# A change to a kernel

A Trainium2 kernel in raw Bass. Each change is traced through the code before it is run; then its result is given, and at the end why.

## The inputs

From the reference program:

~~~python
kernel_name = 'mk_adj_ffn_d1_adj_r2_54eb05'
~~~

The reference program's inputs, by name, type and shape:

~~~text
x: float32 [1354, 256]
adj: float32 [1354, 1354]
L0_gnn_Wq: float32 [256, 2048]
L0_gnn_Wk: float32 [256, 2048]
L0_gnn_Wv: float32 [256, 2048]
L0_gnn_Wout: float32 [2048, 256]
L0_ffn_Wg: float32 [256, 8]
L0_ffn_bg: float32 [8]
L0_ffn_W1: float32 [8, 256, 1024]
L0_ffn_b1: float32 [8, 1024]
L0_ffn_W2: float32 [8, 1024, 256]
L0_ffn_b2: float32 [8, 256]
~~~

## The kernel

This version passes the check below. Parts that the changes do not touch are left out, as marked.

~~~python
from contextlib import ExitStack
import concourse.bass as bass
from concourse import mybir
ALU = mybir.AluOpType
ACT = mybir.ActivationFunctionType
AX = mybir.AxisListType
F32 = mybir.dt.float32
F16 = mybir.dt.float16
I32 = mybir.dt.int32
U32 = mybir.dt.uint32
P = 128
N = 1354
D = 256
H = 8
E = 8
FF = 1024
DT = D // P
FT = FF // P
T = (N + P - 1) // P
TAIL = N - (T - 1) * P
TP = T // 2
NP = T * P
BLOCKS = (2 * N + E * (P - 1)) // P
WIN = N // 8 + 2
PAD = 16
# ... lines 26 to 31 left out
EPS = 1e-5
S_X = 2.0 ** 8
S_W = 2.0 ** 9
S_Q = 2.0 ** 5
S_V = 2.0 ** 8
S_P = 2.0 ** 12
# ... lines 38 to 40 left out
S_ACC = S_P * S_V
S_G = 2.0 ** 10
assert BLOCKS == 4 * QUADS + 1
MASKED = -1.0e6
class Map:
    def __init__(self, arena):
        self.arena, self.at = arena, 0
    def take(self, cols, dt):
        size = 4 if dt in (F32, I32, U32) else 2
        view = self.arena[:, self.at // 2:(self.at + cols * size) // 2]
        self.at += cols * size
        return view if dt == F16 else view.bitcast(dt)
def build(nc, x, adj, Wq, Wk, Wv, Wout, Wg, bg, W1, b1, W2, b2, out, w_split, yn_rows, mix):
    with ExitStack() as ctx:
        def sb(name, shape, dt):
            return ctx.enter_context(nc.sbuf_tensor(name, shape, dt))
        def sem(name):
            return ctx.enter_context(nc.semaphore(name))
        ARENA = 198528 // 2
        arena = sb("arena", [P, ARENA], F16)
        acc = sb("acc", [P, T, D], F32)
# ... lines 62 to 64 left out
        zero = sb("zero", [P, 1], F32)
# ... lines 66 to 72 left out
        act_dummy = sb("act_dummy", [P, 1], F32)
        recip = sb("recip", [P, 1], F32)
        norm = sb("norm", [P, 1], F32)
        stats = sb("stats", [P, T, 6], F32)
        meanvar = sb("meanvar", [P, T, 2], F32)
        std = sb("std", [P, T], F32)
        rstd = sb("rstd", [P, T], F32)
        m = Map(arena)
        wqkv = [m.take(2 * DT * H * D, F16).rearrange("p (s f n) -> p s f n", s=2, f=DT) for _ in range(3)]
# ... lines 82 to 88 left out
        m2.at = at_q
# ... lines 90 to 93 left out
        bias = m.take(T * N, F32).rearrange("p (t n) -> p t n", n=N)
        logits = m.take(N, F32)
        prob = m.take(NP, F32)
        probT = m.take(2 * NP, F16).rearrange("p (s n) -> p s n", s=2)
        at_stage = m.at
        stage = m.take(3 * 1024, F32).rearrange("p (s n) -> p s n", s=3)
# ... lines 100 to 105 stand in the diff
        w1_s = [we[:, :, 2048 * s:2048 * (s + 1)].rearrange("p e (f n) -> p e f n", f=DT) for s in range(2)]
        w2_s = [we[:, :, 4096 + 2048 * s:4096 + 2048 * (s + 1)].rearrange("p e (f n) -> p e f n", f=FT)
                for s in range(2)]
        f_x = f.take(T * 2 * D, F16)
        ynT = f_x.rearrange("p (t s f n) -> p t s f n", t=T, s=2, f=DT)
        xb = f_x[:, 0:XR * 2 * D].rearrange("p (j n) -> p j n", j=XR)
        yb = f_x[:, XR * 2 * D:(XR + YR) * 2 * D].bitcast(F32).rearrange("p (j d) -> p j d", j=YR)
        yn = f.take(T * D, F32).rearrange("p (t d) -> p t d", d=D)
        ynsp = f.take(T * 2 * D, F16).rearrange("p (t s d) -> p t s d", s=2, d=D)
        b2bc = f.take(E * D, F32).rearrange("p (e d) -> p e d", d=D)
        f2 = Map(arena)
        f2.at = f.at
        hid = f.take(FF, F32)
        hT = f.take(2 * FF, F16).rearrange("p (s f n) -> p s f n", s=2, f=FT)
        xT = f.take(2 * D, F16).rearrange("p (s f n) -> p s f n", s=2, f=DT)
        row_hot = f2.take(2 * T * P, F16).rearrange("p (k t n) -> p k t n", k=2, t=T)
        assert f2.at <= f.at
        block_hot = f.take(2 * T * BLOCKS, F16).rearrange("p (k t j) -> p k t j", k=2, t=T)
        block_id = f.take(2 * T * BLOCKS, F16).rearrange("p (k t j) -> p k t j", k=2, t=T)
        f.at = max(f.at, at_stage)
        wg_sb = f.take(DT * E, F32).rearrange("p (f e) -> p f e", f=DT)
        wg_s = f.take(2 * DT * E, F16).rearrange("p (s f e) -> p s f e", s=2, f=DT)
        bgbc = f.take(E, F32)
        rowok = f.take(T * E, F32).rearrange("p (t e) -> p t e", e=E)
        chosen = f.take((T + 1) * E, F16).rearrange("p (t e) -> p t e", e=E)
        tri = f.take(P, F16)
        ones = f.take(P, F16)
        onesr = f.take(E, F32)
        iota_i = f.take(P, I32)
        iota_f = f.take(P, F32)
# ... lines 136 to 138 left out
        ids = f.take(T + 1, F32)
        glog = f.take(T * E, F32).rearrange("p (t e) -> p t e", e=E)
# ... lines 141 to 151 stand in the diff
        rowf = f.take(2 * T, F32).rearrange("p (k t) -> p k t", k=2)
        blockf = f.take(2 * T, F32).rearrange("p (k t) -> p k t", k=2)
        gate = f.take(2 * T, F32).rearrange("p (k t) -> p k t", k=2)
        gate_s = f.take(2 * 2 * T, F16).rearrange("p (s k t) -> p s k t", s=2, k=2)
# ... lines 156 to 163 left out
        block_gate = f.take(2 * 2 * T * BLOCKS, F16).rearrange("p (s k t j) -> p s k t j", s=2, k=2, t=T)
        spare = f.take(BLOCKS, F32)
        token = f.take(BLOCKS, U32)
        slot_gate = f.take(BLOCKS, F32)
# ... lines 168 to 171 left out
        assert f.at <= 2 * ARENA, f.at
        ps = ctx.enter_context(nc.psum_tensor("ps", [P, 8, 512], F32))
        flat = ps[:, :, :].rearrange("p b n -> p (b n)")
# ... lines 175 to 194 stand in the diff
            jcmp_ready jexp_ready jmin_ready block_expert_ready route_ints route_consts
# ... lines 196 to 201 stand in the diff
        assert N // 8 == 169 and N % 8 == 2
        PAIR = (4, 6, 2, 0) * 3 + (2, 0, 4)
        def pair(k):
            b = PAIR[k]
            return ps[:, b:b + 2, :].rearrange("p b (j n) -> p (b j) n", j=2)
        def group_io(k, part, c0):
# ... lines 208 to 212 left out
            return rows[:, 4 * (q % 2):4 * (q % 2) + 4, :], pair(k)[:, :, 0:WIN], S_Q / (S_X * S_W)
        def col(buf, t):
            return buf[:, bass.ds(t, 1)]
        def sl(buf, t):
# ... lines 217 to 223 stand in the diff
            return [eng.snap((word // E ** u) % E, min_val=0, max_val=E - 1) for u in range(5)]
        def token_rows(dram, view):
            left = N + P - NP
            return ((dram[0:NP, :].rearrange("(t p) d -> p t d", p=P), view), (dram[NP:N + P, :], view[0:left, 0, :]))
        block = ctx.enter_context(nc.Block())
        @block.sync
        def _(sp):
            sp.wait_ge(s["x_tail_zero"], 1)
# ... lines 232 to 251 stand in the diff
            def expert_weights(e):
                for q in range(4):
                    sp.wait_ge(s["stage_free"], e * 4 + q + 1)
                    if q < 2:
                        src = W1r[bass.ds(e * D + q * P, P), :]
                        dst = stage[:, q % 2, :]
                    else:
                        src = W2r[bass.ds(e * FF + (q - 2) * 512, 512), :].rearrange("(f p) n -> p f n", p=P)
# ... lines 260 to 267 stand in the diff
            with sp.Fori(1, H) as h:
                wout(h)
                expert_weights(h)
            sp.wait_ge(s["piece_stored"], 16 * 4 * E)
            sp.dma_start(wg_sb, Wg.rearrange("(f p) e -> p f e", p=P)).then_inc(s["gate_in"], 16)
            sp.dma_start(bgbc, bg.partition_broadcast(P)).then_inc(s["gate_in"], 16)
            def expert_in(e):
                sp.dma_start(we[:, e, :].rearrange("p (k n) -> p k n", k=4), w_split[e * P:(e + 1) * P, :, :]).then_inc(expert_loaded[e], 16)
            def experts_in(es):
                for e in es:
                    sp.wait_ge(expert_loaded[e], 16)
                    sp.sem_inc(s["experts_ready"], 1)
            sp.wait_ge(s["proj_done"], GROUPS * H)
            for e in range(4):
                expert_in(e)
            experts_in(range(4))
            sp.wait_ge(s["acc_done"], T * H + 1)
            sp.dma_start(b2bc, b2.partition_broadcast(P)).then_inc(s["b2_loaded"], 16)
            expert_in(4)
            expert_in(5)
            sp.wait_ge(s["ynsp_lo"], T)
            for rows, view in token_rows(yn_rows, ynsp.rearrange("p t s d -> p t (s d)")):
                sp.dma_start(rows, view).then_inc(s["yn_stored"], 16)
            expert_in(6)
            sp.wait_ge(s["base_ready"], 1)
            for rows, view in token_rows(mix, acc[:, :, :]):
                sp.dma_start(rows, view).then_inc(s["base_stored"], 16)
            expert_in(7)
            experts_in(range(4, E))
            sp.wait_ge(s["mixed"], 16 * BLOCKS)
            sp.dma_start(out[:, :], mix[0:N, :]).then_inc(s["out_stored"], 16)
            sp.wait_ge(s["out_stored"], 16)
        @block.gpsimd
        def _(pool):
# ... lines 302 to 306 left out
            pool.wait_ge(s["consts_ready"], 2)
            gp.tensor_scalar(ident16[:], ident[:], 1.0, None, ALU.mult).then_inc(s["consts_ready"], 1)
# ... lines 309 to 314 stand in the diff
                pool.wait_ge(adj_in[k], 16)
                for t in range(a, b):
                    row = bias[:, t, :]
                    gp.tensor_scalar(masked, row, 0.0, HALF * MASKED, ALU.is_equal, ALU.mult).then_inc(s["masks_made"], 1)
                    pool.wait_ge(s["masks_made"], t + 2)
                    gp.tensor_tensor(row, row, masked, ALU.add).then_inc(s["masks_ready"], 1)
# ... lines 321 to 323 left out
            with pool.Fori(0, E) as e:
                for q in range(4):
# ... lines 326 to 328 left out
                    gp.tensor_tensor(src, src, wscale[:].to_broadcast([P, 1024]), ALU.mult).then_inc(s["piece_scaled"], 1)
# ... lines 330 to 369 left out
            for j in range(BLOCKS):
# ... lines 371 to 377 left out
                gp.indirect_dma_start(mix[:, :], bass.IndirectOffsetOnAxis(ap=token[:, j:j + 1], axis=0), yb[:, j % YR, :], None,
                                      compute_op=ALU.add).then_inc(s["mixed"], 16)
        @block.scalar
        def _(act):
            A = nc.scalar
            def copy(dst, src, scale):
                return A.activation(dst, src, ACT.Copy, scale=scale)
            act.wait_ge(s["var_done"], 1)
            A.activation(std[:], std[:], ACT.Sqrt).then_inc(s["std_done"], 1)
            for k in range(TP + 1):
                w = 2 * P if k < TP else P
                act.wait_ge(s["xT_done"], k + 1)
                copy(xnT[:, 0, :, 2 * P * k:2 * P * k + w], ps[:, k, 0:2 * w].rearrange("p (f n) -> p f n", f=DT), S_X
                     ).then_inc(s["xT_hi"], 1)
            act.wait_ge(s["consts_ready"], 5)
# ... lines 393 to 400 stand in the diff
                A.activation(prob[:, 0:N], logits, ACT.Exp, bias=shift[:], scale=1.0 / HALF,
                             accum_out=col(sums, t)).then_inc(s["exp_done"], 1)
            def probs_hi(i):
# ... lines 404 to 410 stand in the diff
                        weights_hi(range(8, 12))
                    if k == 8:
                        act.wait_ge(s["wo_loaded"], 16 * h + 16)
                        copy(wo_s[:, 0, :, :], wo_in, S_W).then_inc(s["wo_hi"], 1)
                    if k == 12:
                        probs(h, 0)
                    act.wait_ge(s["proj_done"], GROUPS * h + k + 1)
                    dst, src, scale = group_io(k, 0, c0)
                    copy(dst, src, scale).then_inc(s["proj_hi"], 1)
                with act.Fori(0, T - 1) as t:
# ... lines 421 to 438 stand in the diff
                if t >= 2:
                    act.wait_ge(s["ynT_done"], t - 1)
                    copy(ynT[:, t - 2, :, :, :].rearrange("p s f n -> p (s f n)"), ynT_ps[(t - 2) % 4], 1.0).then_inc(s["ynT_ready"], 1)
            act.wait_ge(s["gap_ready"], 1)
            A.activation(expgap, gap, ACT.Exp).then_inc(s["expgap_ready"], 1)
            A.activation(act_dummy[:], zero[:], ACT.Gelu)
            def gelu(j, e):
                for ft in range(FT):
                    if ft % 4 == 0:
                        act.wait_ge(s["ex_h"], 2 * j + ft // 4 + 1)
                        act.wait_ge(s["ex_h_lo"], 2 * j + ft // 4 + 1)
# ... lines 450 to 455 left out
            with act.Fori(0, QUADS) as i:
                e = experts_of(A, i)
                for u in range(4):
                    gelu(4 * i + u + 1, e[u + 1])
        @block.vector
        def _(dve):
# ... lines 462 to 483 stand in the diff
                w = 2 * P if k < TP else P
                dve.wait_ge(s["xT_hi"], k + 1)
                V.scalar_tensor_tensor(xnT[:, 1, :, 2 * P * k:2 * P * k + w], ps[:, k, 0:2 * w].rearrange("p (f n) -> p f n", f=DT),
                                       S_X, xnT[:, 0, :, 2 * P * k:2 * P * k + w], ALU.mult, ALU.subtract).then_inc(s["xT_lo"], 1)
            dve.wait_ge(s["b1_done"], 1)
            V.tensor_copy(b1T[:], ps[:, 6, 0:E * FT]).then_inc(s["b1_ready"], 1)
            V.memset(qT[:, :, :, PAD + N - 8:QW], 0.0).then_inc(s["pads_ready"], 1)
            V.memset(vT[:, :, :, PAD + N - 8:QW], 0.0).then_inc(s["pads_ready"], 1)
            def weights_lo(chunks):
# ... lines 493 to 499 stand in the diff
                dve.wait_ge(s["qk_done"], 3 * i + c + 1)
                if c == 0:
                    dve.wait_ge(s["masks_ready"], t + 1)
                V.scalar_tensor_tensor(logits[:, c0:c0 + w], ps[:, S_BANK[c], 0:w], HALF / S_LOGIT,
                                       bias[:, bass.ds(t, 1), c0:c0 + w].rearrange("p t n -> p (t n)"),
                                       ALU.mult, ALU.add).then_inc(s["logits_done"], 1)
            def row_max(h, t, c):
                c0, w = CH[c]
                dve.wait_ge(s["logits_done"], 3 * (h * T + t) + c + 1)
                V.tensor_reduce(chunkmax[:, c:c + 1], logits[:, c0:c0 + w], AX.X, ALU.max).then_inc(s["chunkmax_done"], 1)
            def row_shift(h, t):
                i = h * T + t
                dve.wait_ge(s["chunkmax_done"], 3 * i + 3)
                V.tensor_reduce(col(rowmax, t), chunkmax[:, 0:3], AX.X, ALU.max).then_inc(s["rowmax_ready"], 1)
                dve.wait_ge(s["rowmax_ready"], i + 1)
                V.tensor_scalar(shift[:], col(rowmax, t), -1.0 / HALF, None, ALU.mult).then_inc(s["shift_ready"], 1)
            def probs_lo(i, g_):
                c0, k = PG[g_]
                dve.wait_ge(s["p_hi"], 3 * i + g_ + 1)
                V.scalar_tensor_tensor(probT[:, 1, c0 * P:(c0 + k) * P], ps[:, T_BANK + g_, 0:k * P], S_P,
                                       probT[:, 0, c0 * P:(c0 + k) * P], ALU.mult, ALU.subtract).then_inc(s["p_lo"], 1)
            def gather_rows(h, t):
                i = h * T + t
                V.reciprocal(recip[:], col(sums, t)).then_inc(s["recip_ready"], 1)
                dve.wait_ge(s["recip_ready"], i + 1)
                V.scalar_tensor_tensor(norm[:], col(rowmax, t), 0.5 * HALF * MASKED, recip[:], ALU.is_gt, ALU.mult).then_inc(s["norm_ready"], 1)
# ... lines 526 to 531 stand in the diff
                row_logits(h, t + 1, 0)
                row_max(h, t + 1, 0)
                row_logits(h, t + 1, 1)
                for g_ in range(3):
                    probs_lo(i, g_)
# ... lines 537 to 541 left out
            def head(h, first=False, last=False):
                _, c0 = head_start(h)
                for k in range(GROUPS):
                    if k == 4 and first:
                        weights_lo(range(8, 12))
                        dve.wait_ge(s["xn_ready"], T)
                        V.tensor_scalar(acc[:, :, :], acc[:, :, :], S_ACC, None, ALU.mult).then_inc(s["acc_done"], 1)
                    if k == 8:
                        dve.wait_ge(s["wo_hi"], h + 1)
                        V.scalar_tensor_tensor(wo_s[:, 1, :, :], wo_in, S_W, wo_s[:, 0, :, :], ALU.mult, ALU.subtract).then_inc(s["wo_free"], 1)
                    if k == 12:
                        for c in range(3):
                            row_logits(h, 0, c)
                            row_max(h, 0, c)
                        row_shift(h, 0)
                    dve.wait_ge(s["proj_hi"], GROUPS * h + k + 1)
                    hi, src, scale = group_io(k, 0, c0)
                    lo, _, _ = group_io(k, 1, c0)
                    V.scalar_tensor_tensor(lo, src, scale, hi, ALU.mult, ALU.subtract).then_inc(s["proj_lo"], 1)
                if last:
                    tile(h, 0)
                with dve.Fori(1 if last else 0, T - 1) as t:
# ... lines 564 to 592 stand in the diff
            dve.wait_ge(s["glog_ready"], 1)
            for t in range(T):
                V.max(top8[:, t, :], glog[:, t, :]).then_inc(s["top8_ready"], 1)
            dve.wait_ge(s["top8_ready"], T)
            V.tensor_tensor(gap, top8[:, :, 1], top8[:, :, 0], ALU.subtract).then_inc(s["gap_ready"], 1)
            for t in range(T):
                V.max_index(idx8[:, t, :], top8[:, t, :], glog[:, t, :]).then_inc(s["idx_ready"], 1)
            dve.wait_ge(s["idx_ready"], T)
# ... lines 601 to 613 stand in the diff
            V.reciprocal(gate[:, 0, :], den).then_inc(s["gate1_ready"], 1)
            dve.wait_ge(s["gate1_ready"], 1)
            V.tensor_tensor(gate[:, 1, :], expgap, gate[:, 0, :], ALU.mult).then_inc(s["gate2_ready"], 1)
            dve.wait_ge(s["rank_done"], 1)
            V.tensor_scalar(countsi, rank[:, T, :], float(P - 1), None, ALU.add).then_inc(s["countsi_ready"], 1)
            dve.wait_ge(s["countsi_ready"], 1)
            V.tensor_scalar(padi, countsi, -P, None, ALU.bitwise_and).then_inc(s["padi_ready"], 1)
            dve.wait_ge(s["padi_ready"], 1)
            V.tensor_copy(padf, padi).then_inc(s["padf_ready"], 1)
            dve.wait_ge(s["padf_ready"], 1)
            V.tensor_tensor_scan(ends, onesr, padf, 0.0, ALU.mult, ALU.add).then_inc(s["ends_ready"], 1)
            dve.wait_ge(s["ends_ready"], 1)
            V.tensor_tensor(base, ends, padf, ALU.subtract).then_inc(s["base_e_ready"], 1)
# ... lines 627 to 637 stand in the diff
            dve.wait_ge(s["rowi_ready"], 1)
            V.tensor_copy(rowf, rowi).then_inc(s["rowf_ready"], 1)
            dve.wait_ge(s["rowf_ready"], 1)
            V.tensor_tensor(blockf, slotf, rowf, ALU.subtract).then_inc(s["blockf_ready"], 1)
            dve.wait_ge(s["blockf_ready"], 1)
            for k in range(2):
                V.tensor_tensor(block_hot[:, k, :, :], jb_f.unsqueeze(1).to_broadcast([P, T, BLOCKS]),
                                blockf[:, k, :].unsqueeze(2).to_broadcast([P, T, BLOCKS]), ALU.is_equal).then_inc(s["block_hot_ready"], 1)
            for k in range(2):
                dve.wait_ge(s["block_hot_ready"], k + 1)
                V.tensor_tensor(block_id[:, k, :, :], block_hot[:, k, :, :],
                                ids[:, 0:T].unsqueeze(2).to_broadcast([P, T, BLOCKS]), ALU.mult).then_inc(s["block_id_ready"], 1)
                V.tensor_tensor(row_hot[:, k, :, :], iota_f.unsqueeze(1).to_broadcast([P, T, P]),
                                rowf[:, k, :].unsqueeze(2).to_broadcast([P, T, P]), ALU.is_equal).then_inc(s["row_hot_ready"], 1)
            V.tensor_tensor(jcmp[0:1, :, :], jb_f[0:1, :].unsqueeze(2).to_broadcast([1, BLOCKS, E]),
                            ends[0:1, :].unsqueeze(1).to_broadcast([1, BLOCKS, E]), ALU.is_ge).then_inc(s["jcmp_ready"], 1)
# ... lines 654 to 657 left out
            V.scalar_tensor_tensor(token, token_ps, -1.0, spare, ALU.add, ALU.add).then_inc(s["token_ready"], 1)
# ... lines 659 to 671 left out
            dve.wait_ge(s["gate2_ready"], 1)
            V.tensor_tensor(gate, gate, rowok[:, :, 0].unsqueeze(1).to_broadcast([P, 2, T]), ALU.mult).then_inc(s["gate_ready"], 1)
            dve.wait_ge(s["gate_ready"], 1)
            V.tensor_scalar(gate_s[:, 0, :, :], gate, S_G, None, ALU.mult).then_inc(s["gate_hi"], 1)
            dve.wait_ge(s["gate_hi"], 1)
            V.scalar_tensor_tensor(gate_s[:, 1, :, :], gate, S_G, gate_s[:, 0, :, :], ALU.mult, ALU.subtract).then_inc(s["gate_lo"], 1)
            dve.wait_ge(s["gate_lo"], 1)
            for a in range(2):
# ... lines 680 to 689 stand in the diff
            def h_parts(j):
                for half in range(2):
                    src = hid[:, 512 * half:512 * (half + 1)]
                    hi, lo = (hT[:, k, 4 * half:4 * half + 4, :].rearrange("p f n -> p (f n)") for k in range(2))
                    dve.wait_ge(s["gelu_done"], 2 * j + half + 1)
                    V.tensor_scalar(hi, src, S_H, None, ALU.mult).then_inc(s["ex_h_hi"], 1)
                    dve.wait_ge(s["ex_h_hi"], 2 * j + half + 1)
                    V.scalar_tensor_tensor(lo, src, S_H, hi, ALU.mult, ALU.subtract).then_inc(s["ex_h_lo"], 1)
            def y_rows(j, place, e, ring_used=True):
# ... lines 699 to 701 left out
                V.scalar_tensor_tensor(yb[:, place, :], ps[:, Y_BANK, 0:D], 1.0 / (S_H * S_W), sl(b2bc, e),
                                       ALU.mult, ALU.add).then_inc(s["y_sum"], 1)
                dve.wait_ge(s["y_sum"], j + 1)
                V.tensor_scalar(yb[:, place, :], yb[:, place, :], col(slot_gate, j), None, ALU.mult).then_inc(s["ys_ready"], 1)
            def quad(i, first=False, last=False):
                e = experts_of(V, i)
                for u in range(4):
# ... lines 709 to 711 left out
                    y_rows(j - 1, u % YR, e[u], not first)
# ... lines 713 to 715 left out
            V.memset(dve_credit[:, 1:2], 0.0).then_inc(s["ex_h_lo"], 2)
# ... lines 717 to 723 stand in the diff
                quad(i)
            quad(QUADS - 1, last=True)
        @block.tensor
        def _(pe):
            M = nc.tensor
# ... lines 729 to 745 left out
            def project(h, k, first=False):
                w, dst_dt, half = (wk_s, wq_s, wv_s)[k // 4], k // 2 % 2, k % 2
# ... lines 748 to 763 left out
            def project_out(h, k):
# ... lines 765 to 770 left out
                for j in range(n):
                    at = PAD + (c0 + j) * P
# ... lines 773 to 776 left out
            def scores(h, t, c, first=False):
# ... lines 778 to 780 left out
                at = t * P + PAD
# ... lines 782 to 806 left out
            def head(h, first=False, last=False):
                for k in range(2, 12):
                    project(h, k, first)
                pe.wait_ge(s["proj_lo"], GROUPS * h + 10)
                for c in range(3):
                    scores(h, 0, c, first=True)
                pe.wait_ge(s["wo_free"], h + 2)
                for k in range(12, 15):
                    project_out(h, k)
                with pe.Fori(0, T - 1) as t:
                    scores(h, t + 1, 0)
                    scores(h, t + 1, 1)
                    pe.wait_ge(s["proj_lo"], GROUPS * h + GROUPS)
                    for g_ in range(3):
                        transposes(h, t, g_)
                    scores(h, t + 1, 2)
                    attend(h, t)
                if not last:
                    project(h + 1, 0)
                for g_ in range(3):
                    transposes(h, T - 1, g_)
                if not last:
                    project(h + 1, 1)
                attend(h, T - 1)
            project(0, 0, True)
            project(0, 1, True)
            head(0, first=True)
# ... lines 834 to 840 stand in the diff
                    pe.wait_ge(s["ynsp_lo"], t + 1)
                    if t >= 4:
                        pe.wait_ge(s["ynT_ready"], t - 3)
                    for q in range(2 * DT):
                        last = M.transpose(ynT_ps[t % 4][:, q * P:(q + 1) * P], ynsp[:, t, q // DT, (q % DT) * P:(q % DT + 1) * P], ident16[:])
                    last.then_inc(s["ynT_done"], 1)
                if t >= 1:
                    pe.wait_ge(s["ynT_ready"], t)
                    for ft in range(DT):
                        last = three(glog_ps[:, t - 1, :], lambda a: ynT[:, t - 1, a, ft, :], lambda b: wg_s[:, b, ft, :],
                                     ft == 0, ft == DT - 1)
            last.then_inc(s["gate_done"], 1)
            pe.wait_ge(s["route_consts"], 8)
# ... lines 854 to 860 stand in the diff
                pe.wait_ge(s["row_hot_ready"], k + 1)
                pe.wait_ge(s["block_id_ready"], k + 1)
# ... lines 863 to 875 stand in the diff
                    pe.wait_ge(s["ex_x"], j)
                for q in range(2 * DT):
                    last = M.transpose(xt_bank[:, q * P:(q + 1) * P], xb[:, place, q * P:(q + 1) * P], ident16[:])
                last.then_inc(s["ex_T"], 1)
            def block_H(j, e, first=False):
                pe.wait_ge(s["experts_ready"], e + 1)
                pe.wait_ge(s["ex_x"], j + 1)
                for half in range(2):
                    if not first:
                        pe.wait_ge(s["gelu_done"], 2 * j - 1 + half)
# ... lines 886 to 891 left out
            def block_O(j, e, first=False):
                if not first:
                    pe.wait_ge(s["ys_ready"], j)
                for ft in range(FT):
                    if ft % 4 == 0:
                        pe.wait_ge(s["ex_h_lo"], 2 * j + ft // 4 + 3)
# ... lines 898 to 900 left out
            def quad(i, first=False, last=False):
                e = experts_of(M, i)
                for u in range(4):
# ... lines 904 to 907 left out
                    block_O(j - 1, e[u], first and u == 0)
                if last:
                    block_O(j, e[4])
            pe.wait_ge(s["block_expert_ready"], 1)
# ... lines 912 to 917 stand in the diff
            quad(QUADS - 1, last=True)
_INS = ["x", "adj", "L0_gnn_Wq", "L0_gnn_Wk", "L0_gnn_Wv", "L0_gnn_Wout", "L0_ffn_Wg", "L0_ffn_bg",
# ... lines 920 to 938 left out
~~~

## The check

Each version is built for the chip and then run in the instruction-level simulator with its race detector on. The run must end, and the outputs must be finite and agree with the reference within bounds. A version can fail by a data race, a semaphore race, a deadlock, NaN or inf, wrong values, a read of memory that it has not written, or a refusal by the build. The simulator fills memory that was never written with NaN and refuses most reads of bytes that still belong to an earlier tile.

## Change 1, to the kernel above

~~~diff
--- before.py
+++ after.py
@@ -100,6 +100,10 @@
         assert m.at <= 2 * ARENA, m.at
         split_out = stage[:, 2, :].bitcast(F16).rearrange("p (s n) -> p s n", s=2)
         b1rows = logits[0:E * FT, 0:P]
+        ROOM = 9
+        late = T - -(-ROOM * 1024 // N)
+        w_room = bias[:, late:T, :].rearrange("p t n -> p (t n)")
+        w_in = [w_room[:, 1024 * c:1024 * (c + 1)] for c in range(ROOM)] + [stage[:, c, :] for c in range(3)]
         masked = stage[:, 0:2, :].rearrange("p s n -> p (s n)")[:, 0:N]
         f = Map(arena)
         we = f.take(E * 8192, F16).rearrange("p (e n) -> p e n", e=E)
@@ -141,11 +145,9 @@
         top8 = f.take(T * E, F32).rearrange("p (t e) -> p t e", e=E)
         idx8 = f.take(T * E, U32).rearrange("p (t e) -> p t e", e=E)
         idxf = f.take(T * E, F32).rearrange("p (t e) -> p t e", e=E)
-        one1 = f.take(T * E, F32).rearrange("p (t e) -> p t e", e=E)
-        one2 = f.take(T * E, F32).rearrange("p (t e) -> p t e", e=E)
-        both = f.take(T * E, F32).rearrange("p (t e) -> p t e", e=E)
+        one = f.take(2 * T * E, F32).rearrange("p (k t e) -> p k t e", k=2, e=E)
         slot_e = f.take(T * E, F32).rearrange("p (t e) -> p t e", e=E)
-        pick = f.take(T * E, F32).rearrange("p (t e) -> p t e", e=E)
+        pick = f.take(2 * T * E, F32).rearrange("p (k t e) -> p k t e", k=2, e=E)
         slotf = f.take(2 * T, F32).rearrange("p (k t) -> p k t", k=2)
         sloti = f.take(2 * T, I32).rearrange("p (k t) -> p k t", k=2)
         rowi = f.take(2 * T, I32).rearrange("p (k t) -> p k t", k=2)
@@ -175,20 +177,20 @@
         S_BANK = (6, 7, 5)
         T_BANK, O_BANK = 1, 0
         xt_bank = ps[:, 0, 0:D].bitcast(F16)
-        ynT_ps = [ps[:, b, 0:D].bitcast(F16) for b in range(4)]
+        ynT_ps = [ps[:, b, 0:D].bitcast(F16) for b in (4, 5, 1, 2)]
         H_BANK, Y_BANK = 1, 3
         glog_ps = ps[:, 6, 0:T * E].rearrange("p (t e) -> p t e", e=E)
         rank = ps[:, 7, 0:(T + 1) * E].rearrange("p (t e) -> p t e", e=E)
         token_ps, gate_ps = ps[:, 4, 0:BLOCKS], ps[:, 5, 0:BLOCKS]
         names = """consts_ready x_tail_zero x_loaded b1_loaded stats_done meanvar_done var_done std_done rstd_done
-            xn_ready xT_done xT_hi xT_lo b1_done b1_ready w_loaded0 w_loaded1 w_loaded2 w_hi w_lo
+            xn_ready xT_done xT_hi xT_lo b1_done b1_ready w_hi w_lo
             masks_made masks_ready pads_ready prob_pad
             wo_free wo_loaded wo_hi wo_ready proj_done proj_hi proj_lo
             qk_done logits_done chunkmax_done rowmax_ready shift_ready exp_done t_done p_hi p_lo av_done recip_ready norm_ready acc_done
             stage_free piece_loaded0 piece_loaded1 piece_hi piece_scaled piece_split piece_stored
             stats2_done meanvar2_done var2_done std2_done rstd2_done yn_ready ynsp_hi ynsp_lo ynT_done ynT_ready
             gate_in wg_hi wg_lo gate_done glog_ready top8_ready idx_ready idxf_ready gap_ready expgap_ready den_ready gate1_ready
-            gate2_ready gate_ready onehot_ready chosen_sum chosen_ready rank_done countsi_ready padi_ready padf_ready ends_ready
+            gate2_ready gate_ready onehot_ready chosen_ready rank_done countsi_ready padi_ready padf_ready ends_ready
             base_e_ready slot_e_ready pick_ready slotf_ready sloti_ready rowi_ready rowf_ready blockf_ready
             row_hot_ready block_hot_ready block_id_ready token_done spare_ready token_ready
             gate_hi gate_lo block_gate_ready slot_gate_done slot_gate_ready
@@ -196,6 +198,7 @@
             base_ready yn_stored base_stored b2_loaded experts_ready x_in ex_T ex_x ex_h gelu_done ex_h_hi ex_h_lo ex_o
             y_sum ys_ready mixed out_stored""".split()
         s = {n: sem(n) for n in names}
+        w_loaded = [sem(f"w_loaded{c}") for c in range(12)]
         expert_loaded = [sem(f"expert_loaded{e}") for e in range(E)]
         def head_start(h):
             return 169 * h + h // 4, PAD - (2 * h - 8 * (h // 4))
@@ -217,7 +220,7 @@
             return buf[:, bass.ds(t, 1), :].rearrange("p t n -> p (t n)")
         W1r = W1.rearrange("e k n -> (e k) n")
         W2r = W2.rearrange("e k n -> (e k) n")
-        ADJ = [(0, 1), (1, 5), (5, T - 1), (T - 1, T)]
+        ADJ = [(0, 1), (1, late), (late, T - 1), (T - 1, T)]
         adj_in = [sem(f"adj_in{k}") for k in range(len(ADJ))]
         def experts_of(eng, i):
             word = eng.value_load(block_expert[0:1, bass.ds(i, 1)], min_val=0, max_val=E ** 5 - 1)
@@ -232,20 +235,9 @@
             sp.dma_start(acc[:, 0:T - 1, :], x[0:(T - 1) * P, :].rearrange("(t p) d -> p t d", p=P)).then_inc(s["x_loaded"], 16)
             sp.dma_start(acc[0:TAIL, T - 1, :], x[(T - 1) * P:N, :]).then_inc(s["x_loaded"], 16)
             sp.dma_start(b1rows, b1.rearrange("e (f p) -> (e f) p", p=P)).then_inc(s["b1_loaded"], 16)
-            adj_after = {6: 0, 10: 1}
-            c = 0
-            for w in (Wk, Wq, Wv):
-                for ft in range(DT):
-                    for half in range(2):
-                        if c >= 3:
-                            sp.wait_ge(s["w_lo"], c - 2)
-                        sp.dma_start(stage[:, c % 3, :], w[ft * P:(ft + 1) * P, half * 1024:(half + 1) * 1024]
-                                     ).then_inc(s[f"w_loaded{c % 3}"], 16)
-                        c += 1
-                        if c in adj_after:
-                            a, b = ADJ[adj_after[c]]
-                            sp.dma_start(bias[:, a:b, :], adj[a * P:b * P, :].rearrange("(t p) n -> p t n", p=P)
-                                         ).then_inc(adj_in[adj_after[c]], 16)
+            for c in range(12):
+                w, ft, half = (Wk, Wq, Wv)[c // 4], c // 2 % 2, c % 2
+                sp.dma_start(w_in[c], w[ft * P:(ft + 1) * P, half * 1024:(half + 1) * 1024]).then_inc(w_loaded[c], 16)
             def wout(h):
                 sp.wait_ge(s["wo_free"], h + 1)
                 sp.dma_start(wo_in, Wout[bass.ds(h * D, D), :].rearrange("(f p) n -> p f n", p=P)).then_inc(s["wo_loaded"], 16)
@@ -260,8 +252,10 @@
                         dst = stage[:, q % 2, :].rearrange("p (f n) -> p f n", n=D)
                     sp.dma_start(dst, src).then_inc(s[f"piece_loaded{q % 2}"], 16)
             wout(0)
-            a, b = ADJ[2]
-            sp.dma_start(bias[:, a:b, :], adj[a * P:b * P, :].rearrange("(t p) n -> p t n", p=P)).then_inc(adj_in[2], 16)
+            for k, (a, b) in enumerate(ADJ[0:3]):
+                if k == 2:
+                    sp.wait_ge(s["w_lo"], ROOM)
+                sp.dma_start(bias[:, a:b, :], adj[a * P:b * P, :].rearrange("(t p) n -> p t n", p=P)).then_inc(adj_in[k], 16)
             sp.wait_ge(s["masks_made"], 1)
             sp.dma_start(bias[0:TAIL, T - 1, :], adj[(T - 1) * P:N, :]).then_inc(adj_in[3], 16)
             expert_weights(0)
@@ -309,6 +303,7 @@
             gp.memset(wscale[:], S_W).then_inc(s["consts_ready"], 1)
             gp.memset(zero[:], 0.0).then_inc(s["consts_ready"], 1)
             gp.memset(prob[:, N:NP], 0.0).then_inc(s["prob_pad"], 1)
+            pool.wait_ge(s["w_lo"], ROOM)
             gp.memset(bias[:, T - 1, :], 0.0).then_inc(s["masks_made"], 1)
             pool.wait_ge(s["w_lo"], 12)
             for k, (a, b) in enumerate(ADJ):
@@ -393,8 +388,8 @@
             A.activation(act_dummy[:], zero[:], ACT.Exp)
             def weights_hi(chunks):
                 for c in chunks:
-                    act.wait_ge(s[f"w_loaded{c % 3}"], 16 * (c // 3 + 1))
-                    copy(wqkv[c // 4][:, 0, (c // 2) % 2, (c % 2) * 1024:(c % 2 + 1) * 1024], stage[:, c % 3, :], S_W).then_inc(s["w_hi"], 1)
+                    act.wait_ge(w_loaded[c], 16)
+                    copy(wqkv[c // 4][:, 0, (c // 2) % 2, (c % 2) * 1024:(c % 2 + 1) * 1024], w_in[c], S_W).then_inc(s["w_hi"], 1)
             def probs(h, t):
                 i = h * T + t
                 act.wait_ge(s["shift_ready"], i + 1)
@@ -404,7 +399,7 @@
                 for g_, (c0, k) in enumerate(PG):
                     act.wait_ge(s["t_done"], 3 * i + g_ + 1)
                     copy(probT[:, 0, c0 * P:(c0 + k) * P], ps[:, T_BANK + g_, 0:k * P], S_P).then_inc(s["p_hi"], 1)
-            def head(h, first=False):
+            def head(h, first=False, last=False):
                 _, c0 = head_start(h)
                 for k in range(GROUPS):
                     if k == 4 and first:
@@ -421,18 +416,22 @@
                     i = h * T + t
                     probs_hi(i)
                     probs(h, t + 1)
+                if last:
+                    act.wait_ge(s["var2_done"], 1)
+                    A.activation(std[:, 0:T - 1], std[:, 0:T - 1], ACT.Sqrt).then_inc(s["std2_done"], 1)
                 probs_hi(h * T + T - 1)
             weights_hi(range(8))
             head(0, first=True)
-            with act.Fori(1, H) as h:
+            with act.Fori(1, H - 1) as h:
                 head(h)
-            A.activation(act_dummy[:], zero[:], ACT.Sqrt)
             act.wait_ge(s["gate_in"], 32)
             copy(wg_s[:, 0, :, :], wg_sb, S_W).then_inc(s["wg_hi"], 1)
-            act.wait_ge(s["var2_done"], 1)
-            A.activation(std[:], std[:], ACT.Sqrt).then_inc(s["std2_done"], 1)
-            A.activation(act_dummy[:], zero[:], ACT.Exp)
+            head(H - 1, last=True)
             for t in range(T + 2):
+                if t == 5:
+                    act.wait_ge(s["var2_done"], 2)
+                    A.activation(std[:, T - 1:T], std[:, T - 1:T], ACT.Sqrt).then_inc(s["std2_done"], 1)
+                    A.activation(act_dummy[:], zero[:], ACT.Exp)
                 if t < T:
                     act.wait_ge(s["yn_ready"], t + 1)
                     copy(ynsp[:, t, 0, :], yn[:, t, :], S_X).then_inc(s["ynsp_hi"], 1)
@@ -462,22 +461,24 @@
             V = nc.vector
             def row_stats(tag, t):
                 return V.bn_stats(stats[:, t, :], acc[:, t, :]).then_inc(s["stats%s_done" % tag], 1)
-            def row_scales(tag, eps):
-                dve.wait_ge(s["stats%s_done" % tag], T)
-                for t in range(T):
+            def row_vars(tag, a, b, eps):
+                dve.wait_ge(s["stats%s_done" % tag], b)
+                for t in range(a, b):
                     V.bn_aggr(meanvar[:, t, :], stats[:, t, :]).then_inc(s["meanvar%s_done" % tag], 1)
-                dve.wait_ge(s["meanvar%s_done" % tag], T)
-                V.tensor_scalar(std[:], meanvar[:, :, 1], eps, None, ALU.add).then_inc(s["var%s_done" % tag], 1)
-                dve.wait_ge(s["std%s_done" % tag], 1)
-                V.reciprocal(rstd[:], std[:]).then_inc(s["rstd%s_done" % tag], 1)
-                dve.wait_ge(s["rstd%s_done" % tag], 1)
+                dve.wait_ge(s["meanvar%s_done" % tag], b)
+                V.tensor_scalar(std[:, a:b], meanvar[:, a:b, 1], eps, None, ALU.add).then_inc(s["var%s_done" % tag], 1)
+            def row_scales(tag, a, b, n):
+                dve.wait_ge(s["std%s_done" % tag], n)
+                V.reciprocal(rstd[:, a:b], std[:, a:b]).then_inc(s["rstd%s_done" % tag], 1)
+                dve.wait_ge(s["rstd%s_done" % tag], n)
             def normalise(dst, t):
                 return V.tensor_scalar(dst[:, t, :], acc[:, t, :], meanvar[:, t, 0:1], rstd[:, t:t + 1], ALU.subtract, ALU.mult)
             V.memset(acc[:, T - 1, :], 0.0).then_inc(s["x_tail_zero"], 1)
             dve.wait_ge(s["x_loaded"], 32)
             for t in range(T):
                 row_stats("", t)
-            row_scales("", EPS)
+            row_vars("", 0, T, EPS)
+            row_scales("", 0, T, 1)
             for t in range(T):
                 normalise(xn, t).then_inc(s["xn_ready"], 1)
             for k in range(TP + 1):
@@ -493,7 +494,7 @@
                 for c in chunks:
                     w = wqkv[c // 4][:, :, (c // 2) % 2, (c % 2) * 1024:(c % 2 + 1) * 1024]
                     dve.wait_ge(s["w_hi"], c + 1)
-                    V.scalar_tensor_tensor(w[:, 1, :], stage[:, c % 3, :], S_W, w[:, 0, :], ALU.mult, ALU.subtract).then_inc(s["w_lo"], 1)
+                    V.scalar_tensor_tensor(w[:, 1, :], w_in[c], S_W, w[:, 0, :], ALU.mult, ALU.subtract).then_inc(s["w_lo"], 1)
             def row_logits(h, t, c):
                 i = h * T + t
                 c0, w = CH[c]
@@ -526,6 +527,13 @@
                 dve.wait_ge(s["norm_ready"], i + 1)
                 dve.wait_ge(s["av_done"], i + 1)
                 V.scalar_tensor_tensor(sl(acc, t), ps[:, O_BANK, 0:D], norm[:], sl(acc, t), ALU.mult, ALU.add).then_inc(s["acc_done"], 1)
+            def expert_inputs(t):
+                if t < T:
+                    normalise(yn, t).then_inc(s["yn_ready"], 1)
+                if t >= 1:
+                    dve.wait_ge(s["ynsp_hi"], t)
+                    V.scalar_tensor_tensor(ynsp[:, t - 1, 1, :], yn[:, t - 1, :], S_X, ynsp[:, t - 1, 0, :],
+                                           ALU.mult, ALU.subtract).then_inc(s["ynsp_lo"], 1)
             def tile(h, t):
                 i = h * T + t
                 dve.wait_ge(s["exp_done"], i + 1)
@@ -564,29 +572,37 @@
                     tile(h, t)
                     if last:
                         V.bn_stats(sl(stats, t - 1), sl(acc, t - 1)).then_inc(s["stats2_done"], 1)
-                for g_ in range(3):
-                    probs_lo(h * T + T - 1, g_)
-                gather_rows(h, T - 1)
+                if last:
+                    dve.wait_ge(s["acc_done"], T * H)
+                    row_stats("2", T - 2)
+                    row_vars("2", 0, T - 1, EPS * S_ACC * S_ACC)
+                    for g_ in range(3):
+                        probs_lo(h * T + T - 1, g_)
+                    row_scales("2", 0, T - 1, 1)
+                    for t in range(5):
+                        expert_inputs(t)
+                    gather_rows(h, T - 1)
+                    dve.wait_ge(s["acc_done"], T * H + 1)
+                    row_stats("2", T - 1)
+                    row_vars("2", T - 1, T, EPS * S_ACC * S_ACC)
+                    for t in range(5, T - 1):
+                        expert_inputs(t)
+                    row_scales("2", T - 1, T, 2)
+                    for t in range(T - 1, T + 1):
+                        expert_inputs(t)
+                else:
+                    for g_ in range(3):
+                        probs_lo(h * T + T - 1, g_)
+                    gather_rows(h, T - 1)
             V.memset(dve_credit[:, 0:1], 0.0).then_inc(s["wo_free"], 1)
             weights_lo(range(8))
             head(0, first=True)
             with dve.Fori(1, H - 1) as h:
                 head(h)
-            head(H - 1, last=True)
-            row_stats("2", T - 2)
             dve.wait_ge(s["gate_in"], 32)
             dve.wait_ge(s["wg_hi"], 1)
             V.scalar_tensor_tensor(wg_s[:, 1, :, :], wg_sb, S_W, wg_s[:, 0, :, :], ALU.mult, ALU.subtract).then_inc(s["wg_lo"], 1)
-            dve.wait_ge(s["acc_done"], T * H + 1)
-            row_stats("2", T - 1)
-            row_scales("2", EPS * S_ACC * S_ACC)
-            for t in range(T + 1):
-                if t < T:
-                    normalise(yn, t).then_inc(s["yn_ready"], 1)
-                if t >= 1:
-                    dve.wait_ge(s["ynsp_hi"], t)
-                    V.scalar_tensor_tensor(ynsp[:, t - 1, 1, :], yn[:, t - 1, :], S_X, ynsp[:, t - 1, 0, :],
-                                           ALU.mult, ALU.subtract).then_inc(s["ynsp_lo"], 1)
+            head(H - 1, last=True)
             dve.wait_ge(s["gate_done"], 1)
             V.scalar_tensor_tensor(glog, glog_ps, 1.0 / (S_X * S_W), bgbc.unsqueeze(1).to_broadcast([P, T, E]),
                                    ALU.mult, ALU.add).then_inc(s["glog_ready"], 1)
@@ -601,13 +617,11 @@
             V.tensor_copy(idxf, idx8).then_inc(s["idxf_ready"], 1)
             dve.wait_ge(s["route_consts"], 8)
             dve.wait_ge(s["idxf_ready"], 1)
-            for k, one in enumerate((one1, one2)):
-                V.tensor_tensor(one, iota_f[:, 0:E].unsqueeze(1).to_broadcast([P, T, E]), idxf[:, :, k:k + 1].to_broadcast([P, T, E]),
-                                ALU.is_equal).then_inc(s["onehot_ready"], 1)
+            for k in range(2):
+                V.tensor_tensor(one[:, k, :, :], iota_f[:, 0:E].unsqueeze(1).to_broadcast([P, T, E]),
+                                idxf[:, :, k:k + 1].to_broadcast([P, T, E]), ALU.is_equal).then_inc(s["onehot_ready"], 1)
             dve.wait_ge(s["onehot_ready"], 2)
-            V.tensor_tensor(both, one1, one2, ALU.add).then_inc(s["chosen_sum"], 1)
-            dve.wait_ge(s["chosen_sum"], 1)
-            V.tensor_tensor(chosen[:, 0:T, :], both, rowok, ALU.mult).then_inc(s["chosen_ready"], 1)
+            V.tensor_tensor(chosen[:, 0:T, :], one[:, 0, :, :], one[:, 1, :, :], ALU.add).then_inc(s["chosen_ready"], 1)
             dve.wait_ge(s["expgap_ready"], 1)
             V.tensor_scalar(den, expgap, 1.0, None, ALU.add).then_inc(s["den_ready"], 1)
             dve.wait_ge(s["den_ready"], 1)
@@ -627,11 +641,10 @@
             dve.wait_ge(s["base_e_ready"], 1)
             V.tensor_tensor(slot_e, rank[:, 0:T, :], base.unsqueeze(1).to_broadcast([P, T, E]), ALU.add).then_inc(s["slot_e_ready"], 1)
             dve.wait_ge(s["slot_e_ready"], 1)
-            for k, one in enumerate((one1, one2)):
-                V.tensor_tensor(pick, one, slot_e, ALU.mult).then_inc(s["pick_ready"], 1)
-                dve.wait_ge(s["pick_ready"], k + 1)
-                V.tensor_reduce(slotf[:, k, :], pick, AX.X, ALU.add).then_inc(s["slotf_ready"], 1)
-                dve.wait_ge(s["slotf_ready"], k + 1)
+            V.tensor_tensor(pick, one, slot_e.unsqueeze(1).to_broadcast([P, 2, T, E]), ALU.mult).then_inc(s["pick_ready"], 1)
+            dve.wait_ge(s["pick_ready"], 1)
+            V.tensor_reduce(slotf, pick, AX.X, ALU.add).then_inc(s["slotf_ready"], 1)
+            dve.wait_ge(s["slotf_ready"], 1)
             V.tensor_copy(sloti, slotf).then_inc(s["sloti_ready"], 1)
             dve.wait_ge(s["sloti_ready"], 1)
             V.tensor_scalar(rowi, sloti, P - 1, None, ALU.bitwise_and).then_inc(s["rowi_ready"], 1)
@@ -680,10 +693,6 @@
                 for k in range(2):
                     V.tensor_tensor(block_gate[:, a, k, :, :], block_hot[:, k, :, :],
                                     gate_s[:, a, k, :].unsqueeze(2).to_broadcast([P, T, BLOCKS]), ALU.mult).then_inc(s["block_gate_ready"], 1)
-            V.scalar_tensor_tensor(acc[:, :, :], acc[:, :, :], 1.0 / S_ACC, yn, ALU.mult, ALU.add).then_inc(s["base_ready"], 1)
-            dve.wait_ge(s["slot_gate_done"], 1)
-            V.tensor_scalar(slot_gate, gate_ps, 1.0 / S_G, None, ALU.mult).then_inc(s["slot_gate_ready"], 1)
-            dve.wait_ge(s["slot_gate_ready"], 1)
             def x_parts(j):
                 dve.wait_ge(s["ex_T"], j + 1)
                 V.tensor_copy(xT.rearrange("p s f n -> p (s f n)"), xt_bank).then_inc(s["ex_x"], 1)
@@ -717,7 +726,11 @@
             dve.wait_ge(s["b2_loaded"], 16)
             dve.wait_ge(s["block_expert_ready"], 1)
             x_parts(0)
+            V.scalar_tensor_tensor(acc[:, :, :], acc[:, :, :], 1.0 / S_ACC, yn, ALU.mult, ALU.add).then_inc(s["base_ready"], 1)
             x_parts(1)
+            dve.wait_ge(s["slot_gate_done"], 1)
+            V.tensor_scalar(slot_gate, gate_ps, 1.0 / S_G, None, ALU.mult).then_inc(s["slot_gate_ready"], 1)
+            dve.wait_ge(s["slot_gate_ready"], 1)
             h_parts(0)
             quad(0, first=True)
             with dve.Fori(1, QUADS - 1) as i:
@@ -834,7 +847,6 @@
             with pe.Fori(1, H - 1) as h:
                 head(h)
             head(H - 1, last=True)
-            pe.wait_ge(s["acc_done"], T * H + 1)
             pe.wait_ge(s["wg_lo"], 1)
             for t in range(T + 1):
                 if t < T:
@@ -854,7 +866,8 @@
             pe.wait_ge(s["chosen_ready"], 1)
             M.matmul(rank, ones, chosen[:, T:T + 1, :].to_broadcast([P, T + 1, E]), start=True, stop=False)
             for t in range(T):
-                M.matmul(rank[:, t + 1:T + 1, :], ones, chosen[:, t:t + 1, :].to_broadcast([P, T - t, E]),
+                k = P if t < T - 1 else TAIL
+                M.matmul(rank[:, t + 1:T + 1, :], ones[0:k, :], chosen[0:k, t:t + 1, :].to_broadcast([k, T - t, E]),
                          start=False, stop=False, skip_group_check=True)
             M.matmul(rank, tri, chosen, start=False, stop=True).then_inc(s["rank_done"], 1)
             for k in range(2):
@@ -863,13 +876,6 @@
                 for t in range(T):
                     last = M.matmul(token_ps, row_hot[:, k, t, :], block_id[:, k, t, :], start=k == 0 and t == 0, stop=k == 1 and t == T - 1)
             last.then_inc(s["token_done"], 1)
-            pe.wait_ge(s["block_gate_ready"], 4)
-            for k in range(2):
-                for t in range(T):
-                    for a in range(2):
-                        last = M.matmul(gate_ps, row_hot[:, k, t, :], block_gate[:, a, k, t, :],
-                                        start=k == 0 and t == 0 and a == 0, stop=k == 1 and t == T - 1 and a == 1)
-            last.then_inc(s["slot_gate_done"], 1)
             def block_T(j, place, first=False):
                 pe.wait_ge(s["x_in"], 16 * (j + 1))
                 if not first:
@@ -912,6 +918,13 @@
             block_T(0, 0, first=True)
             block_H(0, experts_of(M, 0)[0], first=True)
             block_T(1, 1)
+            pe.wait_ge(s["block_gate_ready"], 4)
+            for k in range(2):
+                for t in range(T):
+                    for a in range(2):
+                        last = M.matmul(gate_ps, row_hot[:, k, t, :], block_gate[:, a, k, t, :],
+                                        start=k == 0 and t == 0 and a == 0, stop=k == 1 and t == T - 1 and a == 1)
+            last.then_inc(s["slot_gate_done"], 1)
             quad(0, first=True)
             with pe.Fori(1, QUADS - 1) as i:
                 quad(i)
~~~

### Trace

**Step 1, the hunks in order.**
- `w_room`/`w_in`: nine weight chunks go in `bias[:, late:T, :]`, three in `stage`.
- `one1`, `one2`, `both`, `pick` become `one` and a doubled `pick`.
- `ynT_ps` moves from banks 0-3 to 4, 5, 1, 2.
- Semaphores: `w_loaded[0..11]` are new; `w_loaded0..2` and `chosen_sum` go.
- `ADJ` splits at `late`. SP issues all weight loads at once, and the adjacency loads follow.
- Pool waits `w_lo >= ROOM` before the memset of the last bias tile.
- ACT reads `w_in`, runs Sqrt inside the last head, and handles the last column at `t == 5`.
- DVE gets `row_vars`, `row_scales`, `expert_inputs`; part of normalisation overlaps the last head; `wg_lo` comes earlier.
- Routing: `chosen` drops `rowok`; pick and reduce are batched.
- DVE moves `base_ready` and `slot_gate` after `x_parts`.
- PE drops the `acc_done` wait, uses K = TAIL in one rank matmul, and moves the `gate_ps` matmuls after `block_T(1, 1)`.

**Step 2, constants.** T = 11, TAIL = 74, BLOCKS = 3724 // 128 = 29, QUADS = 7. `late` = 11 - ceil(9216/1354) = 11 - 7 = 4. `w_room` has 9478 floats and 9216 are needed. ADJ is (0,1), (1,4), (4,10), (10,11). Replacement sizes: before, 4·T·E floats; after, 2 + 2 of the same, so the map does not grow.

**Step 3, is a weight chunk overwritten while in use?** Chunk 8 covers floats 8192-9215 and reaches tile 10 (from 8124). The memset of tile 10 and the load of tiles 4-9 both wait `w_lo >= 9`. DVE increments `w_lo` in chunk order, each time after `w_hi`, so both readers of chunks 0-8 are finished. Loads of tiles 0-3 miss the room. Chunks 9-11 lie in `stage`, where Pool's masks wait `w_lo >= 12`. Each load has its own semaphore, so no count is shared.

**Step 4, can SP's wait on `w_lo` 9 hang?** Chunk 8 is split at k == 4 of head 0. That needs four projection groups from chunks whose loads were already issued, and `adj_in[2]` is not needed until masking. SP arrives there after `wout(0)`, which needs only the first credit. No cycle. Whether an early buffer such as `xn` overlaps the weight room depends on lines left out.

**Step 5, last head counts.** `stats2_done`: t = 1..9 gives 9, and tile T-2 makes 10, which meets b = 10. `acc_done >= 88` is 1 + 77 + 10, so tile 9 is accumulated. `var2_done` 1 releases ACT's Sqrt, which precedes `probs_hi` of tile 10, and DVE issues it before `probs_lo`. Then `std2_done` 1 and `rstd2_done` 1 follow. The tail gives 11 stats, `var2_done` 2 and `std2_done` 2.

**Step 6, does the ACT/DVE/PE ring lock?** DVE `expert_inputs(4)` needs `ynsp_hi` 4, from ACT t = 3. ACT t = 4 needs `ynT_done` 3, from PE t = 2, which needs `ynsp_lo` 3, from DVE t = 3. ACT at t = 5 waits `var2_done` 2; DVE produces it after `gather_rows`, which needs only PE's `attend`, queued before the transposes. DVE inputs 5-9 then need `ynsp_hi` up to 9, which ACT supplies after its Sqrt. It drains.

**Step 7, banks of the early transposes.** Bank 4 last held projection group 14, and PE waited for `proj_lo`. Bank 5 held score chunk 2, already read before DVE made `ynsp`. Banks 1 and 2 held probability transposes, read by `probs_lo` before `ynsp_lo` 3. Bank 0 stays with attention output while `gather_rows` reads it. Bank 6 for `glog_ps` was read before `ynsp_lo`. No collision.

**Step 8, early `yn` and `ynsp` writes.** In the `f` map, `we` is 131072 bytes, `f_x` ends at 142336, `yn` at 153600, `ynsp` at 164864. The exact offset of `bias` is left out. If it is near 110000, these sit in bias tiles whose last reader, `row_logits` for tile 10, precedes on DVE. Nothing printed shows an overlap with `probT`.

**Step 9, does dropping `rowok` spoil ranks?** The total column takes tile 10 through `ones[0:k]` with k = 74, so padding rows are not counted. The strict-triangle matmul should affect only rows below each source, and padding rows come last. Their slots change from one past the end to increasing numbers. Their gate is still multiplied by `rowok`; how `ids` treats them is left out, but their slots already landed in used ranges before. `pick` as [P, 2, T, E] reduced over X yields [P, 2, T], matching `slotf`. K = 74 starting at partition 0 is an ordinary operand.

**Step 10, the moved `gate_ps` matmuls.** Their stationary operand is `row_hot[:, k, t, :]`. Where does it live? `f2.at = f.at` stands directly before `hid = f.take(FF, F32)`, and `row_hot = f2.take(2 * T * P, F16)` follows. So `row_hot` is 2·11·128·2 = 5632 bytes from the first byte of `hid`. `hid` is 4096 bytes, and `hT` starts at 4096. Thus `row_hot` covers all of `hid` and 1536 bytes of `hT`. `xT` starts at 8192 and is clear, so `x_parts(0)` and `x_parts(1)` do no harm.

**Step 11, who writes `hid` meanwhile?** PE's new order is `block_T(0)`, `block_H(0)`, `block_T(1, 1)`, then the gate matmuls. `block_H(0)` raises `ex_h`. ACT's `gelu(0, ...)` waits `ex_h >= 1` and `ex_h_lo >= 1`. The latter is met by the credit `V.memset(dve_credit[:, 1:2], 0.0).then_inc(s["ex_h_lo"], 2)`, on DVE before `x_parts(0)` and no longer behind `slot_gate_ready`. `gelu` then fills `hid`, which `h_parts` reads. The gelu body itself is left out, but `hid` is the source of `h_parts` after `gelu_done`.

**Step 12, does anything hold gelu back?** Formerly the gate matmuls preceded `block_H(0)` on PE, so `ex_h` implied they were done. Now they come after it, and they wait only `block_gate_ready >= 4`. `slot_gate_done` is awaited by DVE alone in the printed lines. DVE's `hT` writes do come after that wait, so the `hT` part is safe. The `hid` part has ACT writing and PE reading with no edge either way. The Trainium skill's architecture overview says engines run in parallel and synchronise only through semaphores.

**Step 13, would it matter in time?** PE still has `block_T(1)` and 44 matmuls to issue after `ex_h`, with `block_T(1)` also waiting for `ex_x`. Gelu can begin at once. k = 1 slices between bytes 2816 and 4096, and all of k = 0, would become floating activation bits, giving wrong gates too.

**Step 14, weighing.** The weight room, last-head overlap, bank moves and rank change close on printed lines, apart from unseen offsets. The unordered pair is gelu's write of `hid` against the gate matmuls' read of `row_hot`. It exists on every schedule, and the race detector should meet it before the output comparison. Forecast: a data race.

Verdict before the run: it fails with a data race (chance of passing: 5 in 100).

### Result

The version failed with a data race.

~~~text
RaceCondition: Single-core race (core 0)
READ(arena) without proper synchronization with prior op WRITE(arena) which is Activation instruction #529, but this READ is only synchronized with Activation instructions through #527.
Prior Instruction I-1124 : ACT Activation out=[dt.float32@arena_set+43264:[[49632, 128], [1, 128]]] in=[dt.float32@ps_set+512:[[4096, 128], [1, 128]], dt.float32@b1T_set:R[Activation_tmp_1122][[64, 128], [1, 1]], 0.00000762939453125, 0] func=ActivationFunctionType.Gelu 
Current Instruction I-5231 :  PE Matmult wait:S[block_gate_ready]>=4 out=[dt.float32@ps_set+2560:[[4096, 128], [1, 29]]] in=[dt.float16@arena_set+96442:[[99264, 128], [1, 29]], dt.float16@arena_set+86528:[[99264, 128], [1, 128]]] start_tensor_calc=True stop_tensor_calc=False tile_size=(128, 128) tile_position=(0, 0) 
~~~

## Trying a fix

Steps 10 to 12 found this fault. The write at fp32 offset 43264 and the stationary read at fp16 offset 86528 both start at byte 173056, where `hid` and `row_hot[:, 0, 0, :]` begin. With `row_hot` left on the bytes of `hid`, a repair must order the first gelu after the `gate_ps` matmuls; `slot_gate_done` counts their end, and waiting for it on ACT keeps the new PE order.

~~~diff
--- before.py
+++ after.py
@@ -442,4 +442,5 @@
             A.activation(expgap, gap, ACT.Exp).then_inc(s["expgap_ready"], 1)
             A.activation(act_dummy[:], zero[:], ACT.Gelu)
+            act.wait_ge(s["slot_gate_done"], 1)
             def gelu(j, e):
                 for ft in range(FT):
~~~

Every gelu now follows the last read of `row_hot`; the `hT` part already follows it through DVE's own wait. The new wait closes no cycle: the gate matmuls need `block_gate_ready` 4, `block_H(0)` without `gelu_done`, and `block_T(1, 1)` after `x_parts(0)`, none of which needs a gelu. The semaphore is raised once and never lowered. The remaining risk is a later fault that this one hid, such as the padding rows' slots, whose `ids` are on left-out lines. Chance of passing: 87 in 100.

The patched version passed the check.

The run confirms the order: with `act.wait_ge(s["slot_gate_done"], 1)` ahead of the gelus the check passes, and no second fault shows. This cures the fault, though the patched version was not run on a chip. It gives up the overlap of the first gelu with the gate matmuls. Issuing those matmuls on PE between `block_T(0, 0, first=True)` and `block_H(0)` would be another place to mend; that order was not run. The padding rows' `ids` were not tested alone.

## Why change 1 failed

The deciding rule is in the code: `row_hot` and `hid` share bytes, so the writer of one must wait for the last reader of the other. Before the change the gate matmuls stood ahead of `block_H(0)` on PE. Matmuls complete in program order, so `ex_h` implied that those reads were finished. The Trainium skill's architecture overview calls unsynchronised access to the same memory a real hazard, so a chip could compute gates from Gelu bits; not run.

The trace in hindsight. Steps 10 to 12 decided it, and they hold. The 5632 bytes over 4096 plus 1536, and the 44 matmuls, recount correctly; step 8's end of `ynsp` plus 8192 bytes for `b2bc` gives the byte at which `hid` begins. Steps 4 and 8 leaned on left-out offsets, step 9 on how `ids` treats padding rows, and step 11 on the unseen gelu body, whose output the message confirms. The patched version passes with the weight room, bank moves, rank change and last-head overlap in place, which settles those doubts for this check only.

To carry over. When matmuls are moved later on their queue, list the buffers they read, find what shares those bytes, and check whether the next writer was held back only by a semaphore raised after the old position.
